# A change to a kernel

A Trainium2 kernel in raw Bass for eight cores. Each change is traced through the code before it is run; then its result is given, and at the end why.

## The inputs

From the reference program:

~~~python
kernel_name = 'mk_seq_postln_d1_jaxref_1024_cd1a77'
~~~

The reference program's inputs, by name, type and shape, before any split over the cores:

~~~text
L0_attn_x: float32 [16, 2048, 1024]
L0_attn_w_qkv: float32 [1024, 3072]
L0_attn_w_out: float32 [2048, 1024]
L0_attn_alpha: float32 [16]
L0_attn_beta: float32 [16]
L0_ffn_w_gate: int32 [3072, 1024]
L0_ffn_w_up: int32 [3072, 1024]
L0_ffn_w_down: int32 [1024, 3072]
~~~

## The kernel

This version passes the check below. Parts that the changes do not touch are left out, as marked.

~~~python
import numpy as np
import ml_dtypes
from contextlib import ExitStack
import concourse.bass as bass
import concourse.mybir as mybir
from concourse.bass_utils import run_bass_kernel_spmd
F32 = mybir.dt.float32
BF16 = mybir.dt.bfloat16
I32 = mybir.dt.int32
AF = mybir.ActivationFunctionType
OP = mybir.AluOpType
NCORE = 8
SEQ = 2
T = 2048
DM = 1024
NH = 16
ST = 512
NST = T // ST
NCH = ST // 128
NJ = DM // 128
NU = 3072 // 128
NCK = NU // 2
NPR = NJ // 2
NSG = SEQ * NST
NR = 6
W_STEPS = 2 * NJ
N_STEPS = NU
NSTEP = NSG * (W_STEPS + N_STEPS)
S127_2 = float(np.float32(1.0) / (np.float32(127.0) * np.float32(127.0)))
INV_EPS = 1.0e6
CV = {
# ... lines 32 to 38 left out
PE_PRO = ("k0 q0 v0 k1 q1 den0.0 den0.1 v1 k2 q2 den1.0 den1.1 v2 k3 q3 den2.0 "
          "den2.1 v3 den3.0 den3.1 wp0.5")
PE_CY = ("k0 w0 v0 w1 q0 n0.0 den0.0 n0.1 den0.1 k1 n1.0 n1.1 v1 q1 "
# ... lines 42 to 44 left out
ACT_PRO = ("cq0 cq1 cq2 ek0 cq3 eq0 cq4 ek1 cq5 rc0.0 rc0.1 eq1 cq6 cq7 ek2 "
           "cq8 rc1.0 rc1.1 eq2 cq9 cq10 ek3 cq11 rc2.0 rc2.1 eq3 cwp0 "
           "cwp1 rc3.0 rc3.1 cwp2 cwp3 cwp4 cwp5")
ACT_CY = ("ek0 cwo6 cwo7 sqa0 eq0 sqa1 rc0.0 rc0.1 ek1 sqb0 eq1 sqb1 "
# ... lines 49 to 51 left out
DVE_PRO = ("kphi0 sk0.0 sk0.1 kv0 qphi0 sv0.0 sv0.1 stc0 kphi1 sk1.0 sk1.1 "
# ... lines 53 to 55 left out
DVE_CY = ("kphi0 sk0.0 sk0.1 z0.0 z0.1 z0.2 z0.3 kv0 sv0.0 sv0.1 z1.0 z1.1 "
          "nma0 z1.2 z1.3 nma1 qphi0 dr0.0 y0 dr0.1 stc0 nu0.0 nu0.1 y1 "
          "of0.0 r0.0 r0.1 r0.2 r0.3 of0.1 kphi1 sk1.0 sk1.1 r1.0 r1.1 nmb0 "
          "r1.2 r1.3 nmb1 kv1 sv1.0 sv1.1 qphi1 "
          "dr1.0 h0 dr1.1 h1 stc1 nu1.0 nu1.1 h2 of1.0 o0 o1 o2 o3 h3 of1.1 "
          "h4 kphi2 sk2.0 h5 sk2.1 kv2 sv2.0 h6 sv2.1 h7 qphi2 h8 dr2.0 "
          "dr2.1 h9 stc2 nu2.0 nu2.1 h10 of2.0 kphi3 h11 of2.1 sk3.0 h12 "
          "sk3.1 kv3 sv3.0 h13 sv3.1 h14 qphi3 h15 dr3.0 dr3.1 h16 stc3 "
          "nu3.0 nu3.1 h17 of3.0 h18 of3.1 h19 h20 h21 h22 h23")
FROM_NEXT = ("k", "v", "q", "den", "ek", "eq", "rc", "kphi", "sk", "kv", "sv",
             "qphi", "dr", "stc", "nu", "of", "cq", "cwp", "wp")
FROM_LAST = ("n", "r", "nmb", "sqb", "o")
def steps(pro, cyc):
    for cy in range(-1, NSG + 1):
        for tok in (pro if cy < 0 else cyc).split():
            kind = tok.rstrip("0123456789.")
            nums = tok[len(kind):].split(".")
            sg = cy
            if kind in FROM_NEXT:
                sg = cy + 1
            elif kind in FROM_LAST:
                sg = cy - 1
            if 0 <= sg < NSG:
                yield kind, sg, int(nums[0]), int(nums[-1])
def w_step(sg, h2, j):
    return (0 if sg == 0 else W_STEPS + 40 * (sg - 1)) + h2 * NJ + j
def n_step(sg, h2, m):
    return W_STEPS + 40 * sg + (W_STEPS if sg + 1 < NSG else 0) + h2 * NCK + m
def ring_source(n):
    if n < W_STEPS:
        return "w", 0, n // NJ, n % NJ
    sg, r = divmod(n - W_STEPS, 40)
    if sg + 1 < NSG:
        if r < W_STEPS:
            return "w", sg + 1, r // NJ, r % NJ
        r -= W_STEPS
    return "n", sg, r // NCK, r % NCK
def is_cast(n):
    return n < W_STEPS or 2 * W_STEPS <= n < 2 * W_STEPS + N_STEPS
def ring_loads(n):
    return sum(not is_cast(k) for k in range(n % NR, n + 1, NR))
def build_nc():
    nc = bass.Bass("TRN2", target_bir_lowering=False,
                   dynamic_dma_scratch_size=8192)
    x_in = nc.dram_tensor("x", [SEQ, T, DM], F32, kind="ExternalInput").ap()
    wq_in = nc.dram_tensor("wq", [12, 128, 2048], F32,
                           kind="ExternalInput").ap()
    wo_in = nc.dram_tensor("wo", [W_STEPS, 128, 1024], F32,
                           kind="ExternalInput").ap()
    wg_in = nc.dram_tensor("wg", [NCK, 128, 2048], I32,
                           kind="ExternalInput").ap()
    wu_in = nc.dram_tensor("wu", [NCK, 128, 2048], I32,
                           kind="ExternalInput").ap()
    wd_in = nc.dram_tensor("wd", [N_STEPS, 128, 1024], I32,
                           kind="ExternalInput").ap()
    ab_in = nc.dram_tensor("ab", [1, 2 * NH], F32, kind="ExternalInput").ap()
    cv_in = nc.dram_tensor("cv", [128, 8], F32, kind="ExternalInput").ap()
    bones_in = nc.dram_tensor("bones", [128, 128], BF16,
                              kind="ExternalInput").ap()
    ones1_in = nc.dram_tensor("ones1", [1, 128], F32, kind="ExternalInput").ap()
    out_d = nc.dram_tensor("out", [SEQ, T, DM], F32, kind="ExternalOutput").ap()
    wq_s = nc.dram_tensor("wq_s", [12, 128, 2048], BF16, kind="Internal").ap()
    wg_s = nc.dram_tensor("wg_s", [NCK, 128, 2048], BF16, kind="Internal").ap()
    wu_s = nc.dram_tensor("wu_s", [NCK, 128, 2048], BF16, kind="Internal").ap()
    wo_s = nc.dram_tensor("wo_s", [W_STEPS, 128, 1024], BF16,
                          kind="Internal").ap()
    wd_s = nc.dram_tensor("wd_s", [N_STEPS, 128, 1024], BF16,
                          kind="Internal").ap()
    xbf_d = nc.dram_tensor("xbf", [SEQ, T, DM], BF16, kind="Internal").ap()
    ctx = ExitStack()
    e = ctx.enter_context
    def sb(name, cols, dt, parts=128):
        return e(nc.sbuf_tensor(name, [parts, cols], dt))
# ... lines 129 to 136 left out
    wq_buf = sb("wq_buf", 3 * 2048, BF16)
    wg_buf = sb("wg_buf", 3 * 2048, BF16)
    wu_buf = sb("wu_buf", 3 * 2048, BF16)
    ring = sb("ring", NR * 1024, BF16)
    xbm = sb("xbm", NCH * DM, BF16)
    xT = sb("xT", NJ * ST, BF16)
    work = sb("work", NCH * DM, F32)
    ebuf = sb("ebuf", 1024, F32)
    kphi = sb("kphi", 1024, F32)
    kvb = sb("kvb", 1024, F32)
    qb = [sb(f"qb{i}", 1024, F32) for i in range(2)]
    runs = sb("runs", 8 * ST, F32)
    denr = [sb(f"denr{i}", 1024, BF16) for i in range(2)]
    denc = [sb(f"denc{i}", 1024, F32) for i in range(2)]
    concat = sb("concat", 2 * NJ * ST, BF16)
    y1T = sb("y1T", NJ * ST, BF16)
    y1b = [sb(f"y1b{i}", NCH * DM, BF16) for i in range(2)]
    sgb = [sb(f"sgb{i}", ST, BF16) for i in range(4)]
    hbuf = sb("hbuf", NU * ST, BF16)
    junk = sb("junk", DM, BF16)
    pst = sb("pst", 4 * 1024, I32)
    stat = sb("stat", 48, F32)
    for name, (idx, val) in CV.items():
        nc.const_aps.register(F32, val, cv_sb[:, idx:idx + 1])
    A_ps = e(nc.psum_tensor("A_ps", [128, 1024], F32))
    B_ps = e(nc.psum_tensor("B_ps", [128, 1024], F32))
    C_ps = e(nc.psum_tensor("C_ps", [128, 1024], F32))
    D_ps = e(nc.psum_tensor("D_ps", [128, 1024], F32))
    def bank(c):
        return (C_ps, D_ps)[c // 2][:, (c % 2) * 512:(c % 2) * 512 + 512]
    def sem(name):
        return e(nc.semaphore(name))
    s_const = sem("s_const")
    s_x0 = [sem(f"s_x0{i}") for i in range(NCH)]
    s_ast = [sem(f"s_ast{i}") for i in range(3)]
    s_pst = [sem(f"s_pst{i}") for i in range(4)]
    s_xbf = [sem(f"s_xbf{i}") for i in range(NSG)]
    s_xbm = sem("s_xbm")
    s_xt = sem("s_xt")
    s_yt = sem("s_yt")
    s_wq = [sem(f"s_wq{i}") for i in range(3)]
    s_wg = [sem(f"s_wg{i}") for i in range(3)]
    s_wu = [sem(f"s_wu{i}") for i in range(3)]
    s_ring = [sem(f"s_ring{i}") for i in range(NR)]
    s_out = sem("s_out")
    st_wq = [sem(f"st_wq{i}") for i in range(12)]
    st_wo = [sem(f"st_wo{i}") for i in range(8)]
    st_wg = [sem(f"st_wg{i}") for i in range(12)]
    st_wu = [sem(f"st_wu{i}") for i in range(12)]
    st_wd = [sem(f"st_wd{i}") for i in range(12)]
    p_bc = sem("p_bc")
    p_k = sem("p_k")
    p_v = sem("p_v")
    p_q = sem("p_q")
    p_den = sem("p_den")
    p_ring = sem("p_ring")
    p_g = sem("p_g")
    p_u = sem("p_u")
    g_cast = sem("g_cast")
    g_dr = sem("g_dr")
    g_nu = sem("g_nu")
# ... lines 198 to 222 left out
    v_nmb = sem("v_nmb")
    v_y1 = sem("v_y1")
    v_h = sem("v_h")
    v_r2 = sem("v_r2")
    v_o = sem("v_o")
    def cvap(name, parts=128):
        return cv_sb[0:parts, CV[name][0]:CV[name][0] + 1]
    def ast(i):
        return hbuf[:, i % 3 * 4096:i % 3 * 4096 + 4096].bitcast(F32)
    def x_t(sg):
        return xT if sg else y1T
    def two(ap):
        return ap.rearrange("p (o t) -> p o t", o=2)
    def q_twice(a, jj):
        return qb[a % 2][:, jj * 512:(jj + 1) * 512].rearrange(
            "p (o t) -> p o t", o=1).broadcast_to([128, 2, 512])
    def ks_runs(jj):
        return runs[:, jj * 2048 + 1024:jj * 2048 + 2048]
    def kv_runs(jj):
        return runs[:, jj * 2048:jj * 2048 + 1024]
    block = e(nc.Block())
    @block.sync
    def _(s):
        for dst, src in ((cv_sb, cv_in), (bones_sb, bones_in),
                         (ones1_sb, ones1_in), (ab_sb, ab_in)):
            s.dma_start(out=dst[:], in_=src).then_inc(s_const, 16)
        def stage_a(i):
            if i >= 3:
                s.wait_ge(a_cast, i - 2)
            for half in range(2):
                src = (wq_in[i][:, half * 1024:half * 1024 + 1024] if i < 12
                       else wo_in[2 * (i - 12) + half])
                s.dma_start(out=ast(i)[:, half * 1024:half * 1024 + 1024],
                            in_=src).then_inc(s_ast[i % 3], 16)
        def stage_p(n):
            if n >= 4:
                s.wait_ge(g_cast, n - 3)
            if n < 48:
                src = (wg_in, wu_in)[n // 2 % 2][n // 4][
                    :, n % 2 * 1024:n % 2 * 1024 + 1024]
            else:
                src = wd_in[n - 48]
            s.dma_start(out=pst[:, n % 4 * 1024:n % 4 * 1024 + 1024],
                        in_=src).then_inc(s_pst[n % 4], 16)
        def fill_a(i):
            s.wait_ge(a_cast, i + 1)
            if i < 12:
                t = i % 3
                s.dma_start(out=wq_s[i],
                            in_=wq_buf[:, t * 2048:(t + 1) * 2048]).then_inc(
                                st_wq[i], 16)
            else:
                n = 2 * (i - 12)
                s.dma_start(
                    out=wo_s[n:n + 2].rearrange("s p f -> p s f"),
                    in_=ring[:, n % NR * 1024:(n % NR + 2) * 1024].rearrange(
                        "p (s f) -> p s f", s=2)).then_inc(st_wo[n // 2], 16)
            if i + 3 < 20:
                stage_a(i + 3)
        def fill_gu(m):
            slot = m % 3
            for half, (buf, scratch, st) in enumerate((
                    (wg_buf, wg_s, st_wg), (wu_buf, wu_s, st_wu))):
                for a in range(2):
                    n = 4 * m + 2 * half + a
                    s.wait_ge(g_cast, n + 1)
                    stage_p(n + 4)
                s.dma_start(out=scratch[m],
                            in_=buf[:, slot * 2048:(slot + 1) * 2048]
                            ).then_inc(st[m], 16)
        def fill_d(i):
            n = n_step(0, 0, 0) + i
            s.wait_ge(g_cast, 48 + i + 1)
            if i + 4 < N_STEPS:
                stage_p(48 + i + 4)
            s.dma_start(out=wd_s[i],
                        in_=ring[:, n % NR * 1024:(n % NR + 1) * 1024]
                        ).then_inc(st_wd[i // 2], 16)
        def x_transpose(sg):
            sq, st = divmod(sg, NST)
            if sg:
                s.wait_ge(s_xbf[sg], 64)
            if sg > 1:
                s.wait_ge(p_q, 4 * sg)
            for c in range(NCH):
                r0 = st * ST + c * 128
                if sg == 0:
                    s.wait_ge(v_x0, c + 1)
                s.dma_start(
                    out=x_t(sg).ap().rearrange("p (j t) -> p j t", j=NJ)[
                        :, :, c * 128:(c + 1) * 128],
                    in_=(xbf_d[sq, r0:r0 + 128, :] if sg else
                         xbm[:, c * DM:(c + 1) * DM]).rearrange(
                        "p (j f) -> p j f", j=NJ),
                    transpose=True).then_inc(s_xt, 16)
        def y1_transpose(sg):
            for c in range(NCH):
                s.wait_ge(v_y1, sg * 4 + c + 1)
                if sg:
                    s.wait_ge(p_u, NU * sg)
                else:
                    s.wait_ge(p_q, NPR)
                s.dma_start(
                    out=y1T.ap().rearrange("p (j t) -> p j t", j=NJ)[
                        :, :, c * 128:(c + 1) * 128],
                    in_=y1b[sg % 2][:, c * DM:(c + 1) * DM].rearrange(
                        "p (j f) -> p j f", j=NJ),
                    transpose=True).then_inc(s_yt, 16)
        def load_xbm(sg):
            sq, st = divmod(sg, NST)
            s.wait_ge(s_xbf[sg], 64)
            s.wait_ge(v_z, 8 * sg)
            for c in range(NCH):
                r0 = st * ST + c * 128
                s.dma_start(out=xbm[:, c * DM:(c + 1) * DM],
                            in_=xbf_d[sq, r0:r0 + 128, :]).then_inc(s_xbm, 16)
        def after_wo(sg):
            y1_transpose(sg)
            if sg + 1 < NSG:
                load_xbm(sg + 1)
        def load_wq(idx, t):
            i = 3 * (idx % NPR) + t
            s.wait_ge(st_wq[i], 16)
            s.wait_ge((p_k, p_q, p_v)[t], idx)
            s.dma_start(out=wq_buf[:, t * 2048:(t + 1) * 2048],
                        in_=wq_s[i]).then_inc(s_wq[t], 16)
        def load_gu(M):
            if M < NCK:
                fill_gu(M)
                return
            m, slot = M % NCK, M % 3
            s.wait_ge(st_wg[m], 16)
            s.wait_ge(p_g, 2 * (M - 2))
            s.dma_start(out=wg_buf[:, slot * 2048:(slot + 1) * 2048],
                        in_=wg_s[m]).then_inc(s_wg[slot], 16)
            s.wait_ge(st_wu[m], 16)
            s.wait_ge(p_u, 2 * (M - 2))
            s.dma_start(out=wu_buf[:, slot * 2048:(slot + 1) * 2048],
                        in_=wu_s[m]).then_inc(s_wu[slot], 16)
        def load_ring(n):
            kind, sg, h2, i = ring_source(n)
            if sg == 0:
                if kind == "n":
                    fill_d(h2 * NCK + i)
                elif i % 2 == 1:
                    fill_a(12 + n // 2)
                return
            if kind == "w":
                i += h2 * NJ
                s.wait_ge(st_wo[i // 2], 16)
            else:
                i += h2 * NCK
                s.wait_ge(st_wd[i // 2], 32)
            s.wait_ge(p_ring, n - NR + 1)
            s.dma_start(out=ring[:, (n % NR) * 1024:(n % NR + 1) * 1024],
                        in_=(wo_s if kind == "w" else wd_s)[i]).then_inc(
                            s_ring[n % NR], 16)
        for c in range(NCH):
            s.dma_start(out=work[:, c * DM:(c + 1) * DM],
                        in_=x_in[0, c * 128:c * 128 + 128, :]).then_inc(
                            s_x0[c], 16)
        stage_a(0)
        x_transpose(0)
        stage_a(1)
        stage_a(2)
        for i in range(9):
            fill_a(i)
        x_transpose(1)
        for i in range(9, 13):
            fill_a(i)
        load_wq(NPR, 0)
        fill_a(13)
        load_wq(NPR, 1)
        load_wq(NPR, 2)
        for n in range(4):
            stage_p(n)
        for i in range(14, 18):
            fill_a(i)
        fill_gu(0)
        fill_gu(1)
        for kind, sg, a, b in steps("", PE_CY):
            if kind in ("k", "v", "q"):
                idx = sg * NPR + a
                if idx + 1 < NPR * NSG:
                    load_wq(idx + 1, "kqv".index(kind))
                if sg == 1 and kind == "q" and a == 0:
                    fill_gu(2)
                    after_wo(0)
                if kind == "q" and a == NPR - 1 and sg + 1 < NSG:
                    x_transpose(sg + 1)
            elif kind == "w":
                for j in range(6 if sg == 0 and a == 0 else 0, NJ):
                    if w_step(sg, a, j) + NR < NSTEP:
                        load_ring(w_step(sg, a, j) + NR)
            elif kind == "n":
                for m in range(6 * b, 6 * b + 6):
                    if n_step(sg, a, m) + NR < NSTEP:
                        load_ring(n_step(sg, a, m) + NR)
                if a == 0 and b == 0 and sg + 1 < NSG:
                    after_wo(sg + 1)
            elif kind == "g" and a % 2 == 1:
                M = sg * NCK + a // 2 + 3
                if M < NSG * NCK:
                    load_gu(M)
    @block.gpsimd
    def _(g):
        def cast_x(sg):
            sq, st = divmod(sg, NST)
            for c in range(NCH):
                r0 = st * ST + c * 128
                g.dma_start(out=xbf_d[sq, r0:r0 + 128, :],
                            in_=x_in[sq, r0:r0 + 128, :]).then_inc(
                                s_xbf[sg], 16)
        def cast(n, dst):
            g.wait_ge(s_pst[n % 4], 16 * (n // 4 + 1))
            g.tensor_copy(dst, pst[:, n % 4 * 1024:n % 4 * 1024 + 1024]
                          ).then_inc(g_cast, 1)
        def cast_gu(m):
            for half, (buf, used, st) in enumerate(((wg_buf, p_g, st_wg),
                                                    (wu_buf, p_u, st_wu))):
                if m >= 3:
                    g.wait_ge(used, 2 * (m - 2))
                    g.wait_ge(st[m - 3], 16)
                for a in range(2):
                    o = m % 3 * 2048 + a * 1024
                    cast(4 * m + 2 * half + a, buf[:, o:o + 1024])
        for pr in range(NPR):
            if pr == 1:
                cast_x(1)
            g.wait_ge(v_q, pr + 1)
            g.wait_ge(v_scan, 8 * pr + 4)
            for b in range(2):
                if pr:
                    g.wait_ge(p_den, 2 * pr - 1 + b)
                g.tensor_tensor(two(denr[b].ap()), q_twice(pr, b),
                                two(ks_runs(b)), OP.mult).then_inc(g_dr, 1)
            if pr + 1 < NPR:
                g.wait_ge(v_scan, 8 * (pr + 1))
                g.wait_ge(v_st, pr + 1)
                for b in range(2):
                    g.tensor_tensor(two(kv_runs(b)), q_twice(pr, b),
                                    two(kv_runs(b)), OP.mult).then_inc(g_nu, 1)
        for m in range(NCK):
            cast_gu(m)
            if m == 5:
                cast_x(2)
        for i in range(N_STEPS):
            n = n_step(0, 0, 0) + i
            g.wait_ge(p_ring, n - NR + 1)
            if i >= NR:
                g.wait_ge(st_wd[(i - NR) // 2], 32)
            cast(48 + i, ring[:, n % NR * 1024:(n % NR + 1) * 1024])
        cast_x(3)
        for sg in range(NSG):
            sq, st = divmod(sg, NST)
            for c in range(NCH):
                r0 = st * ST + c * 128
                g.wait_ge(v_o, 4 * sg + c + 1)
                g.dma_start(out=out_d[sq, r0:r0 + 128, :],
                            in_=work[:, c * DM:(c + 1) * DM]).then_inc(
                                s_out, 16)
            if sg + 4 < NSG:
                cast_x(sg + 4)
        g.wait_ge(s_out, 64 * NSG)
    @block.tensor
    def _(t):
        t.wait_ge(v_dec, 1)
        t.wait_ge(s_const, 64)
        t.matmul(A_ps[:, 0:2 * NH], ones1_sb[:], dtmp_sb[:], start=True,
                 stop=True).then_inc(p_bc, 1)
        def qkv_group(sg, slot, ps):
            for sub in range(2):
                woff = slot * 2048 + sub * 1024
                for ki in range(NJ):
                    m = t.matmul(
                        ps[:, sub * 512:sub * 512 + 512],
                        wq_buf[:, woff + ki * 128:woff + (ki + 1) * 128],
                        x_t(sg)[:, ki * ST:(ki + 1) * ST],
                        start=(ki == 0), stop=(ki == NJ - 1))
            return m
        def wq_ready(idx, slot):
            if idx < NPR:
                t.wait_ge(a_cast, 3 * idx + slot + 1)
            else:
                t.wait_ge(s_wq[slot], 16 * (idx - 3))
        def ring_ready(n):
            if n < W_STEPS:
                t.wait_ge(a_cast, 12 + n // 2 + 1)
            elif is_cast(n):
                t.wait_ge(g_cast, 48 + n - 2 * W_STEPS + 1)
            else:
                t.wait_ge(s_ring[n % NR], 16 * ring_loads(n))
        def unit(wbuf, U, ps):
            woff = (U // 2 % 3) * 2048 + U % 2 * 1024
            for ki in range(NJ):
                m = t.matmul(
                    ps[:, U % 2 * 512:U % 2 * 512 + 512],
                    wbuf[:, woff + ki * 128:woff + (ki + 1) * 128],
                    y1T[:, ki * ST:(ki + 1) * ST],
                    start=(ki == 0), stop=(ki == NJ - 1))
            return m
        n_kv = n_den = 0
        for kind, sg, a, b in steps(PE_PRO, PE_CY):
            idx = sg * NPR + a
            if kind == "k":
                if a == 0:
                    t.wait_ge(s_xt, 64 * (sg + 1))
                if idx == 0:
                    t.wait_ge(v_dc, 1)
                else:
                    t.wait_ge(a_q, idx)
                wq_ready(idx, 0)
# ... lines 535 to 547 left out
            elif kind == "den":
                if sg == 0:
                    t.wait_ge(g_dr, 2 * idx + b + 1)
                else:
                    t.wait_ge(v_dr, 2 * (idx - NPR) + b + 1)
                t.wait_ge(v_kv, n_kv)
# ... lines 554 to 562 left out
            elif kind in ("w", "wp"):
                h2, js = a, range(NJ)
                if kind == "wp":
                    h2, js = 0, range(a, b + 1)
                elif sg == 0 and a == 0:
                    js = range(6, NJ)
                for j in js:
                    n = w_step(sg, h2, j)
                    ring_ready(n)
                    if h2 == 0:
                        t.wait_ge(v_of, 8 * sg + j + 1)
                    for dec in range(2):
                        kt = dec * NJ + j
                        for c in range(NCH):
                            if j == 0 and dec == 0:
                                if h2 == 1:
                                    t.wait_ge(v_z, 8 * sg + c + 1)
                                elif sg and c == 0:
                                    t.wait_ge(a_sil, NU * sg)
                                elif sg and c == 2:
                                    t.wait_ge(v_h, NU * sg)
                            m = t.matmul(
                                bank(c),
                                concat[:, kt * ST + c * 128:
                                       kt * ST + (c + 1) * 128],
                                ring[:, (n % NR) * 1024 + dec * 512:
                                     (n % NR) * 1024 + dec * 512 + 512],
                                start=(j == 0 and dec == 0),
                                stop=(j == NJ - 1 and dec == 1))
                    m.then_inc(p_ring, 1)
            elif kind == "n":
                for k in range(6 * b, 6 * b + 6):
                    n = n_step(sg, a, k)
                    ring_ready(n)
                    for half in range(2):
                        kt = 2 * k + half
                        for c in range(NCH):
                            if kt == 0:
                                if a == 1:
                                    t.wait_ge(v_r2, 8 * sg + c + 1)
                                elif sg + 1 < NSG:
                                    t.wait_ge(v_z, 8 * (sg + 1) + 4 + c + 1)
                                elif c == 0:
                                    t.wait_ge(v_h, NU * NSG)
                            m = t.matmul(
                                bank(c),
                                hbuf[:, kt * ST + c * 128:
                                     kt * ST + (c + 1) * 128],
                                ring[:, (n % NR) * 1024 + half * 512:
                                     (n % NR) * 1024 + half * 512 + 512],
                                start=(kt == 0), stop=(kt == NU - 1))
                    m.then_inc(p_ring, 1)
            elif kind == "g":
                U = sg * NU + a
                M = U // 2
                if a == 0:
                    t.wait_ge(s_yt, 64 * (sg + 1))
                if a >= 2:
                    t.wait_ge(a_sil, U - 1)
                elif sg:
                    t.wait_ge(v_r2, 8 * (sg - 1) + 4 + a + 1)
                else:
                    t.wait_ge(v_z, 4 + a + 1)
                if M < NCK:
                    t.wait_ge(g_cast, 4 * M + 2)
                else:
                    t.wait_ge(s_wg[M % 3], 16 * (M // 3 - 3))
                unit(wg_buf, U, C_ps).then_inc(p_g, 1)
                if a >= 2:
                    t.wait_ge(v_h, U - 1)
                elif sg:
                    t.wait_ge(v_r2, 8 * (sg - 1) + 4 + 2 + a + 1)
                else:
                    t.wait_ge(v_z, 4 + 2 + a + 1)
                if M < NCK:
                    t.wait_ge(g_cast, 4 * M + 4)
                else:
                    t.wait_ge(s_wu[M % 3], 16 * (M // 3 - 3))
                unit(wu_buf, U, D_ps).then_inc(p_u, 1)
    @block.scalar
    def _(s):
        s.wait_ge(s_const, 64)
        s.activation(dtmp_sb[:], ab_sb[:], AF.Sigmoid).then_inc(a_dec, 1)
        s.wait_ge(a_dec, 1)
        s.activation(dtmp_sb[:], dtmp_sb[:], AF.Relu,
                     bias=cvap("neg_eps8", 1)).then_inc(a_dec, 1)
        def cast(i, dst):
            s.wait_ge(s_ast[i % 3], 32 * (i // 3 + 1))
            s.activation(dst, ast(i), AF.Copy).then_inc(a_cast, 1)
        n_sq = n_lnv = 0
        for kind, sg, a, b in steps(ACT_PRO, ACT_CY):
            idx = sg * NPR + a
            n = 2 * idx + b
            if kind == "cq":
                pr, t = divmod(a, 3)
                if pr:
                    s.wait_ge((p_k, p_q, p_v)[t], pr)
                    s.wait_ge(st_wq[a - 3], 16)
                cast(a, wq_buf[:, t * 2048:(t + 1) * 2048])
            elif kind == "cwp" or (kind == "cwo" and sg == 0):
                n0 = 2 * a
                if n0 >= NR:
                    s.wait_ge(p_ring, n0 + 2 - NR)
                    s.wait_ge(st_wo[a - 3], 16)
                cast(12 + a, ring[:, n0 % NR * 1024:(n0 % NR + 2) * 1024])
            elif kind == "ek":
                s.wait_ge(p_k, idx + 1)
# ... lines 670 to 693 left out
            elif kind in ("sqa", "sqb"):
                so = 0 if kind == "sqa" else 24
                if kind == "sqa":
                    s.wait_ge(v_nma, 2 * sg + a + 1)
                else:
                    s.wait_ge(v_nmb, 2 * sg + a + 1)
                for c in (2 * a, 2 * a + 1):
                    if n_sq:
                        s.wait_ge(a_sq, n_sq)
                    s.activation(
                        junk[:], work[:, c * DM:(c + 1) * DM],
                        AF.Square, bias=stat[:, so + 8 + c:so + 9 + c],
                        accum_out=stat[:, so + 12 + c:so + 13 + c]
# ... lines 707 to 715 left out
                s.activation(rs, rs, AF.Exp, scale=cvap("neghalf")).then_inc(
                    a_rsta if kind == "sqa" else a_rstb, 1)
            elif kind == "s":
                U = sg * NU + a
                s.wait_ge(p_g, U + 1)
                if U >= 4:
                    s.wait_ge(v_h, U - 3)
# ... lines 723 to 726 left out
    def _(v):
# ... lines 728 to 731 left out
        v.tensor_copy(dbc_sb[:], A_ps[:, 0:2 * NH]).then_inc(v_dc, 1)
        for c in range(NCH):
            v.wait_ge(s_x0[c], 16)
            v.tensor_copy(xbm[:, c * DM:(c + 1) * DM],
                          work[:, c * DM:(c + 1) * DM]).then_inc(v_x0, 1)
        v.wait_ge(v_dc, 1)
        for dec in range(2):
# ... lines 739 to 744 left out
        v.wait_ge(v_dc, 5)
        def scans(sg, a, jj, src, dst, kd):
            j = 2 * a + jj
            for dec in range(2):
                sidx = j * 4 + kd * 2 + dec
                v.tensor_tensor_scan(
                    dst[:, dec * 512:(dec + 1) * 512],
                    dcols_sb[:, dec * 8 + j:dec * 8 + j + 1]
                    .broadcast_to([128, 512]),
                    src[:, jj * 512:(jj + 1) * 512],
                    0.0 if sg % NST == 0 else states_sb[:, sidx:sidx + 1],
                    OP.mult, OP.add).then_inc(v_scan, 1)
        n_add = 0
        for kind, sg, a, b in steps(DVE_PRO, DVE_CY):
            idx = sg * NPR + a
            n = 2 * idx + b
            if kind == "kphi":
                v.wait_ge(a_k, idx + 1)
                v.scalar_tensor_tensor(kphi[:], ebuf[:], 1.0, kphi[:],
                                       OP.min, OP.add).then_inc(v_kphi, 1)
            elif kind == "sk":
                v.wait_ge(v_kphi, idx + 1)
# ... lines 767 to 783 left out
            elif kind == "qphi":
                v.wait_ge(a_q, idx + 1)
                q = qb[a % 2]
                v.scalar_tensor_tensor(q[:], ebuf[:], 1.0, q[:], OP.min,
                                       OP.add).then_inc(v_q, 1)
            elif kind == "dr":
# ... lines 790 to 806 left out
            elif kind == "of":
                if idx < NPR - 1:
                    v.wait_ge(g_nu, n + 1)
                else:
                    v.wait_ge(v_nu, n - 5)
                v.wait_ge(a_rc, n + 1)
# ... lines 813 to 817 left out
            elif kind == "z":
                if b == 0:
                    v.wait_ge(p_ring, w_step(sg, a, NJ - 1) + 1)
                    if sg == 0:
                        v.wait_ge(v_x0, NCH)
                    else:
                        v.wait_ge(s_xbm, 64 * sg)
                    if sg > 1:
                        v.wait_ge(s_out, 64 * (sg - 1))
                o = b * DM + a * 512
                v.scalar_tensor_tensor(
# ... lines 829 to 853 left out
            elif kind == "h":
                U = sg * NU + a
                v.wait_ge(a_sil, U + 1)
                v.wait_ge(p_u, U + 1)
                v.tensor_tensor(hbuf[:, a * ST:(a + 1) * ST],
                                D_ps[:, U % 2 * 512:U % 2 * 512 + 512],
                                sgb[U % 4][:], OP.mult).then_inc(v_h, 1)
            elif kind == "r":
                v.wait_ge(p_ring, n_step(sg, a, NCK - 1) + 1)
                v.wait_ge(v_y1, 4 * min(sg + 2, NSG))
                if sg + 1 == NSG:
                    v.wait_ge(s_out, 64 * sg)
                o = b * DM + a * 512
                v.scalar_tensor_tensor(
# ... lines 868 to 882 left out
            elif kind == "o":
                v.wait_ge(a_rstb, 2 * sg + a // 2 + 1)
                z = work[:, a * DM:(a + 1) * DM]
                v.tensor_scalar(z, z, stat[:, 32 + a:33 + a],
                                stat[:, 40 + a:41 + a],
                                OP.add, OP.mult).then_inc(v_o, 1)
    ctx.close()
    return nc
def _prep_weights(w_qkv, w_out, w_gate, w_up, w_down):
    def tile_kmaj(w, t):
        return (w[:, t * 128:(t + 1) * 128].reshape(NJ, 128, 128)
                .transpose(1, 0, 2).reshape(128, NJ * 128))
# ... lines 895 to 901 left out
    for h2 in range(2):
# ... lines 903 to 910 left out
    wg = np.empty((NCK, 128, 2048), dtype=np.int32)
    wu = np.empty((NCK, 128, 2048), dtype=np.int32)
# ... lines 913 to 917 left out
    for h2 in range(2):
# ... lines 919 to 927 left out
    wq, wo, wg, wu, wd = _prep_weights(
        np.asarray(L0_attn_w_qkv, dtype=np.float32),
        np.asarray(L0_attn_w_out, dtype=np.float32),
        np.asarray(L0_ffn_w_gate, dtype=np.int32),
        np.asarray(L0_ffn_w_up, dtype=np.int32),
        np.asarray(L0_ffn_w_down, dtype=np.int32))
# ... lines 934 to 951 left out
def kernel(L0_attn_x, L0_attn_w_qkv, L0_attn_w_out, L0_attn_alpha,
           L0_attn_beta, L0_ffn_w_gate, L0_ffn_w_up, L0_ffn_w_down):
    in_maps = make_inputs(L0_attn_x, L0_attn_w_qkv, L0_attn_w_out,
                          L0_attn_alpha, L0_attn_beta, L0_ffn_w_gate,
                          L0_ffn_w_up, L0_ffn_w_down)
    nc = build_nc()
    res = run_bass_kernel_spmd(nc, in_maps, core_ids=list(range(NCORE)))
    out = np.concatenate(
        [np.asarray(r["out"], dtype=np.float32) for r in res.results], axis=0)
    return out.reshape(16, T, DM)
~~~

## The check

Each version is built for the chip and then run in the instruction-level simulator with its race detector on. The run must end, and the outputs must be finite and agree with the reference within bounds. A version can fail by a data race, a semaphore race, a deadlock, NaN or inf, wrong values, a read of memory that it has not written, or a refusal by the build. The simulator fills memory that was never written with NaN and refuses most reads of bytes that still belong to an earlier tile. The race detector takes semaphore waits and drains, with what follows from them, as order. Queue order serves between TensorE's matmuls and transposes, except in the row-tile case below; on another engine it does not order a compute instruction's write after an earlier compute instruction's read, whatever the distance. It also counts as data races, when nothing orders them, two engines on one PSUM bank and 32-partition quadrant, reads included; two matmuls from different row tiles of one tiling mode into one bank and quadrant; and two Pool instructions in which different Q7 cores both read or both write the same 16 partitions, the cores being counted from each operand's start partition. A wait on an engine's compute instruction covers its earlier compute instructions. Most reads of SBUF or PSUM bytes last written under another tensor's name are refused, padding included.

## Change 1, to the kernel above

~~~diff
--- before.py
+++ after.py
@@ -90,10 +90,40 @@
             return "w", sg + 1, r // NJ, r % NJ
         r -= W_STEPS
     return "n", sg, r // NCK, r % NCK
+def u_last(m):
+    return 1 + m % 3
+def d_last(i):
+    return 1 + i // 2 % 3
+def u_cast(M):
+    return M // NCK <= u_last(M % NCK)
 def is_cast(n):
-    return n < W_STEPS or 2 * W_STEPS <= n < 2 * W_STEPS + N_STEPS
+    kind, sg, h2, i = ring_source(n)
+    return sg == 0 if kind == "w" else sg <= d_last(h2 * NCK + i)
+def is_stored(n):
+    kind, sg, h2, i = ring_source(n)
+    return sg == (0 if kind == "w" else d_last(h2 * NCK + i))
 def ring_loads(n):
     return sum(not is_cast(k) for k in range(n % NR, n + 1, NR))
+def u_loads(M):
+    return sum(not u_cast(k) for k in range(M % 3, M + 1, 3))
+def gu_tiles(M):
+    if M < NCK:
+        yield "g", M, 0
+        yield "g", M, 1
+    if u_cast(M):
+        yield "u", M, 0
+        yield "u", M, 1
+def pool_tiles():
+    for M in range(3):
+        yield from gu_tiles(M)
+    for sg in range(NSG):
+        for M in range(NCK * sg + 3, min(NCK * sg + 15, NCK * NSG)):
+            yield from gu_tiles(M)
+        for i in range(N_STEPS):
+            if sg <= d_last(i):
+                yield "d", sg, i
+TILES = list(pool_tiles())
+TILE_NO = {t: n for n, t in enumerate(TILES)}
 def build_nc():
     nc = bass.Bass("TRN2", target_bir_lowering=False,
                    dynamic_dma_scratch_size=8192)
@@ -183,7 +213,7 @@
     st_wo = [sem(f"st_wo{i}") for i in range(8)]
     st_wg = [sem(f"st_wg{i}") for i in range(12)]
     st_wu = [sem(f"st_wu{i}") for i in range(12)]
-    st_wd = [sem(f"st_wd{i}") for i in range(12)]
+    st_wd = [sem(f"st_wd{i}") for i in range(N_STEPS)]
     p_bc = sem("p_bc")
     p_k = sem("p_k")
     p_v = sem("p_v")
@@ -229,6 +259,12 @@
         return cv_sb[0:parts, CV[name][0]:CV[name][0] + 1]
     def ast(i):
         return hbuf[:, i % 3 * 4096:i % 3 * 4096 + 4096].bitcast(F32)
+    def ring_stored(eng, n):
+        kind, sg, h2, i = ring_source(n)
+        if is_stored(n) and kind == "w":
+            eng.wait_ge(st_wo[(h2 * NJ + i) // 2], 16)
+        elif is_stored(n):
+            eng.wait_ge(st_wd[h2 * NCK + i], 16)
     def x_t(sg):
         return xT if sg else y1T
     def two(ap):
@@ -255,13 +291,16 @@
                 s.dma_start(out=ast(i)[:, half * 1024:half * 1024 + 1024],
                             in_=src).then_inc(s_ast[i % 3], 16)
         def stage_p(n):
+            if n >= len(TILES):
+                return
             if n >= 4:
                 s.wait_ge(g_cast, n - 3)
-            if n < 48:
-                src = (wg_in, wu_in)[n // 2 % 2][n // 4][
-                    :, n % 2 * 1024:n % 2 * 1024 + 1024]
+            kind, M, a = TILES[n]
+            if kind == "d":
+                src = wd_in[a]
             else:
-                src = wd_in[n - 48]
+                src = (wg_in if kind == "g" else wu_in)[M % NCK][
+                    :, a * 1024:a * 1024 + 1024]
             s.dma_start(out=pst[:, n % 4 * 1024:n % 4 * 1024 + 1024],
                         in_=src).then_inc(s_pst[n % 4], 16)
         def fill_a(i):
@@ -279,25 +318,9 @@
                         "p (s f) -> p s f", s=2)).then_inc(st_wo[n // 2], 16)
             if i + 3 < 20:
                 stage_a(i + 3)
-        def fill_gu(m):
-            slot = m % 3
-            for half, (buf, scratch, st) in enumerate((
-                    (wg_buf, wg_s, st_wg), (wu_buf, wu_s, st_wu))):
-                for a in range(2):
-                    n = 4 * m + 2 * half + a
-                    s.wait_ge(g_cast, n + 1)
-                    stage_p(n + 4)
-                s.dma_start(out=scratch[m],
-                            in_=buf[:, slot * 2048:(slot + 1) * 2048]
-                            ).then_inc(st[m], 16)
-        def fill_d(i):
-            n = n_step(0, 0, 0) + i
-            s.wait_ge(g_cast, 48 + i + 1)
-            if i + 4 < N_STEPS:
-                stage_p(48 + i + 4)
-            s.dma_start(out=wd_s[i],
-                        in_=ring[:, n % NR * 1024:(n % NR + 1) * 1024]
-                        ).then_inc(st_wd[i // 2], 16)
+        def fill_p(n):
+            s.wait_ge(g_cast, n + 1)
+            stage_p(n + 4)
         def x_transpose(sg):
             sq, st = divmod(sg, NST)
             if sg:
@@ -347,36 +370,54 @@
             s.dma_start(out=wq_buf[:, t * 2048:(t + 1) * 2048],
                         in_=wq_s[i]).then_inc(s_wq[t], 16)
         def load_gu(M):
-            if M < NCK:
-                fill_gu(M)
-                return
-            m, slot = M % NCK, M % 3
-            s.wait_ge(st_wg[m], 16)
-            s.wait_ge(p_g, 2 * (M - 2))
-            s.dma_start(out=wg_buf[:, slot * 2048:(slot + 1) * 2048],
-                        in_=wg_s[m]).then_inc(s_wg[slot], 16)
-            s.wait_ge(st_wu[m], 16)
-            s.wait_ge(p_u, 2 * (M - 2))
-            s.dma_start(out=wu_buf[:, slot * 2048:(slot + 1) * 2048],
-                        in_=wu_s[m]).then_inc(s_wu[slot], 16)
+            sg, m = divmod(M, NCK)
+            slot = M % 3
+            wg = wg_buf[:, slot * 2048:(slot + 1) * 2048]
+            wu = wu_buf[:, slot * 2048:(slot + 1) * 2048]
+            if sg == 0:
+                for a in range(2):
+                    fill_p(TILE_NO["g", M, a])
+                s.dma_start(out=wg_s[m], in_=wg).then_inc(st_wg[m], 16)
+            else:
+                s.wait_ge(st_wg[m], 16)
+                if M - 3 < NCK:
+                    s.wait_ge(st_wg[M - 3], 16)
+                s.wait_ge(p_g, 2 * (M - 2))
+                s.dma_start(out=wg, in_=wg_s[m]).then_inc(s_wg[slot], 16)
+            if u_cast(M):
+                for a in range(2):
+                    fill_p(TILE_NO["u", M, a])
+                if sg == u_last(m):
+                    s.dma_start(out=wu_s[m], in_=wu).then_inc(st_wu[m], 16)
+            else:
+                s.wait_ge(st_wu[m], 16)
+                if (M - 3) // NCK == u_last((M - 3) % NCK):
+                    s.wait_ge(st_wu[(M - 3) % NCK], 16)
+                s.wait_ge(p_u, 2 * (M - 2))
+                s.dma_start(out=wu, in_=wu_s[m]).then_inc(s_wu[slot], 16)
         def load_ring(n):
             kind, sg, h2, i = ring_source(n)
-            if sg == 0:
-                if kind == "n":
-                    fill_d(h2 * NCK + i)
-                elif i % 2 == 1:
-                    fill_a(12 + n // 2)
-                return
+            here = ring[:, n % NR * 1024:(n % NR + 1) * 1024]
             if kind == "w":
                 i += h2 * NJ
+                if sg == 0:
+                    if i % 2 == 1:
+                        fill_a(12 + n // 2)
+                    return
                 s.wait_ge(st_wo[i // 2], 16)
             else:
                 i += h2 * NCK
-                s.wait_ge(st_wd[i // 2], 32)
+                if sg <= d_last(i):
+                    fill_p(TILE_NO["d", sg, i])
+                    if sg == d_last(i):
+                        s.dma_start(out=wd_s[i], in_=here).then_inc(
+                            st_wd[i], 16)
+                    return
+                s.wait_ge(st_wd[i], 16)
             s.wait_ge(p_ring, n - NR + 1)
-            s.dma_start(out=ring[:, (n % NR) * 1024:(n % NR + 1) * 1024],
-                        in_=(wo_s if kind == "w" else wd_s)[i]).then_inc(
-                            s_ring[n % NR], 16)
+            ring_stored(s, n - NR)
+            s.dma_start(out=here, in_=(wo_s if kind == "w" else wd_s)[i]
+                        ).then_inc(s_ring[n % NR], 16)
         for c in range(NCH):
             s.dma_start(out=work[:, c * DM:(c + 1) * DM],
                         in_=x_in[0, c * 128:c * 128 + 128, :]).then_inc(
@@ -398,15 +439,15 @@
             stage_p(n)
         for i in range(14, 18):
             fill_a(i)
-        fill_gu(0)
-        fill_gu(1)
+        load_gu(0)
+        load_gu(1)
         for kind, sg, a, b in steps("", PE_CY):
             if kind in ("k", "v", "q"):
                 idx = sg * NPR + a
                 if idx + 1 < NPR * NSG:
                     load_wq(idx + 1, "kqv".index(kind))
                 if sg == 1 and kind == "q" and a == 0:
-                    fill_gu(2)
+                    load_gu(2)
                     after_wo(0)
                 if kind == "q" and a == NPR - 1 and sg + 1 < NSG:
                     x_transpose(sg + 1)
@@ -437,15 +478,31 @@
             g.wait_ge(s_pst[n % 4], 16 * (n // 4 + 1))
             g.tensor_copy(dst, pst[:, n % 4 * 1024:n % 4 * 1024 + 1024]
                           ).then_inc(g_cast, 1)
-        def cast_gu(m):
-            for half, (buf, used, st) in enumerate(((wg_buf, p_g, st_wg),
-                                                    (wu_buf, p_u, st_wu))):
-                if m >= 3:
-                    g.wait_ge(used, 2 * (m - 2))
-                    g.wait_ge(st[m - 3], 16)
-                for a in range(2):
-                    o = m % 3 * 2048 + a * 1024
-                    cast(4 * m + 2 * half + a, buf[:, o:o + 1024])
+        def cast_gu(M):
+            for kind, _, a in gu_tiles(M):
+                used, st, buf, last = ((p_g, st_wg, wg_buf, 0) if kind == "g"
+                                       else (p_u, st_wu, wu_buf,
+                                             u_last((M - 3) % NCK)))
+                if M >= 3:
+                    g.wait_ge(used, 2 * (M - 2))
+                    if (M - 3) // NCK == last:
+                        g.wait_ge(st[(M - 3) % NCK], 16)
+                o = M % 3 * 2048 + a * 1024
+                cast(TILE_NO[kind, M, a], buf[:, o:o + 1024])
+        def cast_d(sg, i):
+            n = n_step(sg, 0, 0) + i
+            g.wait_ge(p_ring, n - NR + 1)
+            ring_stored(g, n - NR)
+            cast(TILE_NO["d", sg, i],
+                 ring[:, n % NR * 1024:(n % NR + 1) * 1024])
+        def store_out(sg):
+            sq, st = divmod(sg, NST)
+            for c in range(NCH):
+                r0 = st * ST + c * 128
+                g.wait_ge(v_o, 4 * sg + c + 1)
+                g.dma_start(out=out_d[sq, r0:r0 + 128, :],
+                            in_=work[:, c * DM:(c + 1) * DM]).then_inc(
+                                s_out, 16)
         for pr in range(NPR):
             if pr == 1:
                 cast_x(1)
@@ -462,27 +519,21 @@
                 for b in range(2):
                     g.tensor_tensor(two(kv_runs(b)), q_twice(pr, b),
                                     two(kv_runs(b)), OP.mult).then_inc(g_nu, 1)
-        for m in range(NCK):
-            cast_gu(m)
-            if m == 5:
-                cast_x(2)
-        for i in range(N_STEPS):
-            n = n_step(0, 0, 0) + i
-            g.wait_ge(p_ring, n - NR + 1)
-            if i >= NR:
-                g.wait_ge(st_wd[(i - NR) // 2], 32)
-            cast(48 + i, ring[:, n % NR * 1024:(n % NR + 1) * 1024])
-        cast_x(3)
+        for M in range(3):
+            cast_gu(M)
         for sg in range(NSG):
-            sq, st = divmod(sg, NST)
-            for c in range(NCH):
-                r0 = st * ST + c * 128
-                g.wait_ge(v_o, 4 * sg + c + 1)
-                g.dma_start(out=out_d[sq, r0:r0 + 128, :],
-                            in_=work[:, c * DM:(c + 1) * DM]).then_inc(
-                                s_out, 16)
-            if sg + 4 < NSG:
-                cast_x(sg + 4)
+            for M in range(NCK * sg + 3, min(NCK * sg + 15, NCK * NSG)):
+                cast_gu(M)
+                if sg == 0 and M == 5:
+                    cast_x(2)
+                if sg and M == NCK * sg + 4:
+                    store_out(sg - 1)
+                    if sg + 2 < NSG:
+                        cast_x(sg + 2)
+            for i in range(N_STEPS):
+                if sg <= d_last(i):
+                    cast_d(sg, i)
+        store_out(NSG - 1)
         g.wait_ge(s_out, 64 * NSG)
     @block.tensor
     def _(t):
@@ -509,7 +560,8 @@
             if n < W_STEPS:
                 t.wait_ge(a_cast, 12 + n // 2 + 1)
             elif is_cast(n):
-                t.wait_ge(g_cast, 48 + n - 2 * W_STEPS + 1)
+                _, sg, h2, i = ring_source(n)
+                t.wait_ge(g_cast, TILE_NO["d", sg, h2 * NCK + i] + 1)
             else:
                 t.wait_ge(s_ring[n % NR], 16 * ring_loads(n))
         def unit(wbuf, U, ps):
@@ -624,7 +676,7 @@
                 else:
                     t.wait_ge(v_z, 4 + a + 1)
                 if M < NCK:
-                    t.wait_ge(g_cast, 4 * M + 2)
+                    t.wait_ge(g_cast, TILE_NO["g", M, 1] + 1)
                 else:
                     t.wait_ge(s_wg[M % 3], 16 * (M // 3 - 3))
                 unit(wg_buf, U, C_ps).then_inc(p_g, 1)
@@ -634,10 +686,10 @@
                     t.wait_ge(v_r2, 8 * (sg - 1) + 4 + 2 + a + 1)
                 else:
                     t.wait_ge(v_z, 4 + 2 + a + 1)
-                if M < NCK:
-                    t.wait_ge(g_cast, 4 * M + 4)
+                if u_cast(M):
+                    t.wait_ge(g_cast, TILE_NO["u", M, 1] + 1)
                 else:
-                    t.wait_ge(s_wu[M % 3], 16 * (M // 3 - 3))
+                    t.wait_ge(s_wu[M % 3], 16 * u_loads(M))
                 unit(wu_buf, U, D_ps).then_inc(p_u, 1)
     @block.scalar
     def _(s):
~~~

### Trace

1. Hunks in diff order.
   - Helpers: `u_last`, `d_last`, `u_cast`, new `is_cast`, `is_stored`, `u_loads`, the list `TILES` and its index `TILE_NO`.
   - `st_wd` grows from 12 to 24 semaphores.
   - `ring_stored` waits for a store out of a ring slot.
   - `stage_p` reads its source from `TILES`. `fill_gu` and `fill_d` go; `fill_p` comes.
   - `load_gu` and `load_ring` choose between cast, cast with store, and load. Buffers: `wg_buf`, `wu_buf`, `ring`, `pst`.
   - Pool: `cast_gu(M)`, `cast_d`, `store_out`, and a new order of casts, `cast_x` and stores.
   - PE: wait values on `g_cast` and `s_wu`.

2. Which tiles are cast? NCK is 12, so slot M%3 equals m%3. Up tiles in slot 0 are cast through sg 1, slot 1 through sg 2, slot 2 through sg 3. Gate tiles are cast only for M<12. Down tile i is cast through sg 1, 2 or 3 by `i // 2 % 3`. Each is stored once, at its last cast.

3. Does Sync call `fill_p` in `TILES` order? Before the loop come `load_gu(0)`, `load_gu(1)`; `load_gu(2)` is at cycle 0's `q0`. Tokens g1..g23 of cycle sg give M = 12sg+3..12sg+14. Down tiles of sg load in cycle sg+1: `w1` j=2..7 loads i=0..5, `n0.0` 6..11, `n0.1` 12..17, `n1.0` 18..23. The printed head of `PE_CY` has all four n tokens and no g token before them. `pool_tiles` has the same order: M 0..2, then per sg M=12sg+3..+14, then d. Within an M<12 tile both use g0 g1 u0 u1. They agree.

4. `pst`: four tiles are staged first, then `stage_p(n+4)` waits `g_cast` n+1, so the slot was read. Pool waits `s_pst[n % 4]` at 16*(n//4+1). One DMA at a time raises each slot's semaphore, and the full 16 is awaited, as the Trainium skill's DMA page requires. The length guard stops the last calls.

5. `wu_buf` in slot 0. M=0: cast, no store. M=9: cast, no store. M=12: Pool waits `p_u` 20, so unit 19 (M=9) has finished; `9 // 12 == 1` is false and no store was issued. M=12 is stored, since sg 1 equals `u_last(0)`. M=15: Pool waits `st_wu[0]`, as 12//12 = 1. M=21 is stored; M=24 is loaded: Sync waits `st_wu[0]`, `st_wu[9]` and `p_u` 44. All prior reads and writes are covered.

6. PE counts for it: at M=24 `u_loads` gives 1, so 16. Slot 1 starts at M=37 and slot 2 at M=50, each again giving 16. For gate M=12, 12//3-3 = 1, also 16. The next load in the slot waits for PE's use of the previous one, so two increments never race.

7. `wg_buf`: at M=12 Sync waits `st_wg[0]`, then `st_wg[9]` and `p_g` 20. At M=15, `M - 3 < NCK` is false and the slot held a loaded tile, closed by `p_g` 26. For M<12, Pool waits `st_wg[M - 3]`.

8. Ring. n=16 reuses n=10, stored from w0: `ring_stored` waits `st_wo[5]`, issued by `fill_a(17)` before the loop. n=20 and 21 need `st_wo[7]`, issued when `load_ring(15)` calls `fill_a(19)` earlier. n=32 is down tile 0 of sg 0; n-6=26 is a loaded w(1) step, so `p_ring` 27 is enough. For sg 1, n=72 is tile 0, stored (`d_last` 1); n=78 is tile 6, for which Pool waits `st_wd[0]`. Sync issued that store in `load_ring(72)`, before `fill_p` of n=78. For sg 2 tile 0, n=112, Sync waits `st_wd[0]` and loads.

9. `ring_loads` skips exactly the steps that return early in `load_ring`. For n=112, slot 4, noncast steps are counted by the same `is_cast`, and `s_ring` is raised only by the final DMA. The last group's `n_step(7,0,0)` is 296, matching `ring_source`.

10. Can Pool and Sync block each other at the down tiles? At `w1` Sync waits for tile 5, which needs PE's whole w1. That needs z0 of this cycle, which may need `s_out` 64*(sg-1). `store_out(sg-2)` is in Pool's loop sg-1, before d(sg-1). The k0 and v0 weights were loaded in the preceding cycle. No cycle.

11. Can the moved stores block? In loop sg Pool casts M=12sg+3 (`p_u` 24sg+2) and 12sg+4 (`p_u` 24sg+4), then waits `v_o` for sg-1. `DVE_CY` puts o0..o3 after h2 and before h3. PE's unit 3 waits h1, unit 4 waits h2, so `p_u` 24sg+4 comes without o. The tiles for both M are within the four staged after d(sg-1). DVE before o needs k1, v1, q1, whose weights Sync issues at the a=0 tokens, ahead of any g. Units up to 5 use M up to 12sg+2, loaded in the previous cycle. Sync may then stall at g5 on `fill_p` until the stores issue, but nothing ahead of o needs that later load. Parts of `PE_CY` and `ACT_CY` are left out, so their exact positions cannot be checked.

12. `cast_x(sg+2)` now sits in loop sg, and `x_transpose(sg+2)` is at q3 of cycle sg. In cycle 0, `cast_x(2)` still follows M=5 with the same 4-tile staging and Sync waits, so its order is unchanged. That order requires g3 to precede q3 in the token list, because M=5 is staged by `load_gu(4)`. Hence in later cycles M=12sg+4 is handled before q3 as well. `load_xbm(sg+1)` needs a cast one loop earlier. Casts 3..7 come from sg 1..5; 1 and 2 remain explicit.

13. `work`: `store_out` waits `v_o`; z waits `s_out` 64*(sg-1), and the last r waits 64*7. `store_out(6)` is in loop 7, and `store_out(7)` follows the loop. The range for sg=7 is 87..95 and contains 88, so the store is not skipped.

14. PE waits name the second half of each pair or the exact down tile; Pool increments `g_cast` in `TILES` order. `wd_s`, `wu_s` are loaded only after their one store's 16. The copies retain int32 input and bf16 output in SBUF, legal on Pool. Twelve more semaphores bring the printed declarations to roughly 130; the hidden ones are few lines more.

15. No fault was found. The riskiest new access is Pool's cast over a ring slot whose old tile Sync is storing; `ring_stored(g, n - NR)` closes it, with `wait_ge(p_ring, n - NR + 1)` for PE. The residual risk is a deadlock through the omitted token order around the moved stores. The forecast is a pass.

Verdict before the run: it passes the check (chance of passing: 88 in 100).

### Result

The version passed the check. It also gave the right result on a Trainium2 chip.

## Why change 1 passed

A near version failed with a semaphore race:

~~~text
SemaphoreRace: Pool (I-2803) waits for semaphore $184 st_wd1 >= 16, which can be met by SP (I-1071) (incremented it to 16) and also by SP (I-1075) (incremented it to 32): on hardware the wait may pass after either.
~~~

From that version to this one:

~~~diff
--- before.py
+++ after.py
@@ -214,5 +214,5 @@
     st_wg = [sem(f"st_wg{i}") for i in range(12)]
     st_wu = [sem(f"st_wu{i}") for i in range(12)]
-    st_wd = [sem(f"st_wd{i}") for i in range(12)]
+    st_wd = [sem(f"st_wd{i}") for i in range(N_STEPS)]
     p_bc = sem("p_bc")
     p_k = sem("p_k")
@@ -265,5 +265,5 @@
             eng.wait_ge(st_wo[(h2 * NJ + i) // 2], 16)
         elif is_stored(n):
-            eng.wait_ge(st_wd[(h2 * NCK + i) // 2], 16 + 16 * (i % 2))
+            eng.wait_ge(st_wd[h2 * NCK + i], 16)
     def x_t(sg):
         return xT if sg else y1T
@@ -412,7 +412,7 @@
                     if sg == d_last(i):
                         s.dma_start(out=wd_s[i], in_=here).then_inc(
-                            st_wd[i // 2], 16)
+                            st_wd[i], 16)
                     return
-                s.wait_ge(st_wd[i // 2], 32)
+                s.wait_ge(st_wd[i], 16)
             s.wait_ge(p_ring, n - NR + 1)
             ring_stored(s, n - NR)
~~~

The place where the near version broke is the store of a down tile out of `ring`, which is now waited for one tile at a time. The base kernel stored two tiles into one semaphore but waited only for 32, the full pair. The change has the cast or load six steps later wait for a single tile through `ring_stored`, and what keeps that exact is `st_wd = [sem(f"st_wd{i}") for i in range(N_STEPS)]` with `eng.wait_ge(st_wd[h2 * NCK + i], 16)`: one increment, one wait value.

The near version kept one semaphore per pair and waited `16 + 16 * (i % 2)`. Its message names Pool waiting on st_wd1 for 16, which the store taking it to 16 or the one taking it to 32 can meet. Index 1 is tiles 2 and 3, and Pool's only wait for 16 on it is that for tile 2 (sg 2, step 114) before the cast of tile 8 (step 120) in the same slot. Nothing holds tile 3's store until that wait has passed or tile 2's store has completed.

The rule is the message's. The Trainium skill's DMA page agrees: two DMAs in flight on one semaphore can fill a count before either has landed. For the near version on a chip (not run), Pool could then overwrite a slot still being stored.

The trace in hindsight. The forecast was right; step 8 decided it, closing the slot reuse with `st_wd[0]` at steps 72 and 78, though without saying why each of these stores has its own semaphore.

Step 3 is false at the end: "Down tiles of sg load in cycle sg+1" fails for sg 7, whose tiles 0 to 5 (steps 296 to 301) load in cycle 7 at `n1.1`; they are plain loads, so nothing follows. Step 14's "roughly 130" recounts to 123 printed semaphores. Step 11's "In loop sg Pool casts M=12sg+3 (`p_u` 24sg+2) and 12sg+4" holds in full only for sg 1: by `u_cast`, sg 2 casts only 12sg+4 and later groups cast neither, so Pool then has fewer waits before `v_o` and nothing breaks. In step 8, "w0" has to be read as the w of sg 0, since n=10 falls under token `w1`.

Steps 11 and 12 rested on token order in left-out lines and on the base kernel passing; the pass settles the deadlock doubt in the simulator, and the chip run gave the right result.

To carry over. When a change turns a wait for a whole pair of DMA stores into a wait for one of them, check that each store on the same semaphore that the wait does not count is ordered after the wait or after the completion of the stores it counts; otherwise give each separately awaited store its own.
